# Tail of a fused attention and LoRA-MoE layer in raw Bass: releasing the transpose banks earlier, splitting the normalised activations from SBUF, and reordering the final PE and DVE work

A Trainium2 kernel in raw Bass, reviewed for correctness before it was run.

## The reference

~~~python
import numpy as np
import jax
import jax.numpy as jnp
def _softmax(x, axis=-1):
    return jax.nn.softmax(x, axis=axis)
def _gelu(x):
    return jax.nn.gelu(x, approximate=True)
def _silu(x):
    return jax.nn.silu(x)
def _sigmoid(x):
    return jax.nn.sigmoid(x)
def _layernorm(x, axis=-1, eps=1e-05):
    m = jnp.mean(x, axis=axis, keepdims=True)
    v = jnp.var(x, axis=axis, keepdims=True)
    return (x - m) / jnp.sqrt(v + eps)
def _scatter_add(tgt, idx, src, axis=0):
    return tgt.at[idx].add(src)
def _segment_sum(src, seg, n):
    return jax.ops.segment_sum(src, seg, n)
kernel_name = 'mk_seq_preln_d1_jaxref_r8_c68e51'
def setup_inputs(seed: int=0):
    np.random.seed(seed)
    _w = jnp.asarray
    def _L0_attn_setup():
        import jax, jax.numpy as jnp
        import numpy as np
        HIDDEN = 512
        HEAD_DIM = 128
        N_Q_HEADS = 32
        N_KV_HEADS = 8
        SLIDING_WINDOW = 128
        ROPE_THETA = 10000.0
        BATCH, SEQ = (1, 256)
        def _rope(t, pos):
            d = t.shape[-1]
            half = d // 2
            inv_freq = ROPE_THETA ** (-jnp.arange(half, dtype=jnp.float32) / half)
            ang = pos[:, None].astype(jnp.float32) * inv_freq[None, :]
            cos = jnp.cos(ang)[None, :, None, :]
            sin = jnp.sin(ang)[None, :, None, :]
            t1, t2 = (t[..., :half], t[..., half:])
            return jnp.concatenate([t1 * cos - t2 * sin, t1 * sin + t2 * cos], axis=-1)
        key = jax.random.key(seed)
        ks = jax.random.split(key, 5)
        w_scale = HIDDEN ** (-0.5)
        return {'x': jax.random.normal(ks[0], (BATCH, SEQ, HIDDEN), jnp.float32), 'wq': jax.random.normal(ks[1], (HIDDEN, N_Q_HEADS * HEAD_DIM), jnp.float32) * w_scale, 'wk': jax.random.normal(ks[2], (HIDDEN, N_KV_HEADS * HEAD_DIM), jnp.float32) * w_scale, 'wv': jax.random.normal(ks[3], (HIDDEN, N_KV_HEADS * HEAD_DIM), jnp.float32) * w_scale, 'wo': jax.random.normal(ks[4], (N_Q_HEADS * HEAD_DIM, HIDDEN), jnp.float32) * w_scale}
    _L0_attn_in = _L0_attn_setup()
    def _L0_ffn_setup():
        import jax, jax.numpy as jnp
        import numpy as np
        B, S, D, O, E, R = (4, 256, 512, 512, 8, 16)
        SCALING = 32.0 / 16.0
        MAX_THRESHOLD = 0.125
        key = jax.random.key(seed)
        ks = jax.random.split(key, 8)
        return {'x': jax.random.normal(ks[0], (B, S, D), jnp.float32), 'W_base': jax.random.normal(ks[1], (O, D), jnp.float32) * (1.0 / np.sqrt(D)), 'b_base': jax.random.normal(ks[2], (O,), jnp.float32) * 0.02, 'W_gate': jax.random.normal(ks[3], (E, D), jnp.float32) * (1.0 / np.sqrt(D)), 'W_thr': jax.random.normal(ks[4], (D,), jnp.float32) * (1.0 / np.sqrt(D)), 'b_thr': jax.random.normal(ks[5], (1,), jnp.float32) * 0.02, 'A_w': jax.random.normal(ks[6], (E, R, D), jnp.float32) * (1.0 / np.sqrt(D)), 'B_w': jax.random.normal(ks[7], (E, O, R), jnp.float32) * (1.0 / np.sqrt(R))}
    _L0_ffn_in = _L0_ffn_setup()
    _d = {'L0_attn_x': _L0_attn_in['x'], 'L0_attn_wq': _L0_attn_in['wq'], 'L0_attn_wk': _L0_attn_in['wk'], 'L0_attn_wv': _L0_attn_in['wv'], 'L0_attn_wo': _L0_attn_in['wo'], 'L0_ffn_W_base': _L0_ffn_in['W_base'], 'L0_ffn_b_base': _L0_ffn_in['b_base'], 'L0_ffn_W_gate': _L0_ffn_in['W_gate'], 'L0_ffn_W_thr': _L0_ffn_in['W_thr'], 'L0_ffn_b_thr': _L0_ffn_in['b_thr'], 'L0_ffn_A_w': _L0_ffn_in['A_w'], 'L0_ffn_B_w': _L0_ffn_in['B_w']}
    _x0 = _d['L0_attn_x']
    _d['L0_attn_x'] = jax.random.normal(jax.random.fold_in(jax.random.key(seed), 1), (2, 512, 512), dtype=_x0.dtype)
    del _x0
    return _d
def reference(L0_attn_x, L0_attn_wq, L0_attn_wk, L0_attn_wv, L0_attn_wo, L0_ffn_W_base, L0_ffn_b_base, L0_ffn_W_gate, L0_ffn_W_thr, L0_ffn_b_thr, L0_ffn_A_w, L0_ffn_B_w):
    def _L0_attn_ref(x, wq, wk, wv, wo):
        import jax, jax.numpy as jnp
        import numpy as np
        HIDDEN = 512
        HEAD_DIM = 128
        N_Q_HEADS = 32
        N_KV_HEADS = 8
        SLIDING_WINDOW = 128
        ROPE_THETA = 10000.0
        BATCH, SEQ = (1, 256)
        def _rope(t, pos):
            d = t.shape[-1]
            half = d // 2
            inv_freq = ROPE_THETA ** (-jnp.arange(half, dtype=jnp.float32) / half)
            ang = pos[:, None].astype(jnp.float32) * inv_freq[None, :]
            cos = jnp.cos(ang)[None, :, None, :]
            sin = jnp.sin(ang)[None, :, None, :]
            t1, t2 = (t[..., :half], t[..., half:])
            return jnp.concatenate([t1 * cos - t2 * sin, t1 * sin + t2 * cos], axis=-1)
        B, S, _ = x.shape
        G = N_Q_HEADS // N_KV_HEADS
        sm_scale = HEAD_DIM ** (-0.5)
        q = (x @ wq).reshape(B, S, N_Q_HEADS, HEAD_DIM)
        k = (x @ wk).reshape(B, S, N_KV_HEADS, HEAD_DIM)
        v = (x @ wv).reshape(B, S, N_KV_HEADS, HEAD_DIM)
        pos = jnp.arange(S)
        q = _rope(q, pos)
        k = _rope(k, pos)
        qg = q.reshape(B, S, N_KV_HEADS, G, HEAD_DIM)
        scores = jnp.einsum('bqhgd,bshd->bhgqs', qg, k) * sm_scale
        i = pos[:, None]
        j = pos[None, :]
        allowed = (j <= i) & (j > i - SLIDING_WINDOW)
        neg = jnp.finfo(scores.dtype).min
        scores = jnp.where(allowed[None, None, None], scores, neg)
        attn = jax.nn.softmax(scores, axis=-1)
        out = jnp.einsum('bhgqs,bshd->bqhgd', attn, v).reshape(B, S, N_Q_HEADS * HEAD_DIM)
        return out @ wo
    def _L0_ffn_ref(x, W_base, b_base, W_gate, W_thr, b_thr, A_w, B_w):
        import jax, jax.numpy as jnp
        import numpy as np
        B, S, D, O, E, R = (4, 256, 512, 512, 8, 16)
        SCALING = 32.0 / 16.0
        MAX_THRESHOLD = 0.125
        base = jnp.einsum('bsd,od->bso', x, W_base) + b_base
        xf = x.reshape(-1, D)
        gate = jax.nn.softmax(xf @ W_gate.T, axis=-1)
        thr = jax.nn.sigmoid(xf @ W_thr + b_thr[0]) * MAX_THRESHOLD
        adapted = gate - thr[:, None]
        selected = (adapted >= 0).astype(x.dtype)
        w = adapted * selected
        wsum = jnp.sum(w, axis=-1, keepdims=True)
        wsum = jnp.where(wsum == 0, jnp.ones_like(wsum), wsum)
        w = w / wsum
        h = jnp.einsum('nd,erd->ner', xf, A_w)
        moe = jnp.einsum('ner,ne,eor->no', h, w, B_w) * SCALING
        return base + moe.reshape(base.shape)
    x = L0_attn_x
    x = x + _L0_attn_ref(_layernorm(x, axis=-1), L0_attn_wq, L0_attn_wk, L0_attn_wv, L0_attn_wo)
    x = x + _L0_ffn_ref(_layernorm(x, axis=-1), L0_ffn_W_base, L0_ffn_b_base, L0_ffn_W_gate, L0_ffn_W_thr, L0_ffn_b_thr, L0_ffn_A_w, L0_ffn_B_w)
    return x
_drawn_inputs = setup_inputs
def setup_inputs(seed=0):
    import zlib
    import numpy as np
    out = dict(_drawn_inputs(seed))
    spreads = {}
    factors = {'L0_ffn_b_base': 5.8}
    for name, (base, spread) in spreads.items():
        noise = np.random.default_rng([zlib.crc32(name.encode()), seed]).standard_normal(out[name].shape)
        drawn = base * np.exp(spread * noise) if base else spread * noise
        out[name] = jnp.asarray(drawn.astype(out[name].dtype))
    for name, factor in factors.items():
        out[name] = (out[name] * factor).astype(out[name].dtype)
    return out
~~~

## The kernel before

This version passed the check below.

Parts that the change does not touch are left out, as marked.

~~~python
import numpy as np
import concourse.bass as bass
from concourse import mybir
from contextlib import ExitStack
F32 = mybir.dt.float32
F32R = mybir.dt.float32r
ALU = mybir.AluOpType
ACT = mybir.ActivationFunctionType
AX = mybir.AxisListType
BATCH, SEQ, HIDDEN = 2, 512, 512
HEADS, KV_HEADS, D = 32, 8, 128
PER_GROUP = HEADS // KV_HEADS
TOKENS = BATCH * SEQ
P = 128
KT = HIDDEN // P
QB = SEQ // P
BLOCKS = TOKENS // P
SM_SCALE = float(D) ** -0.5
MASKED = -1.0e38
LOWEST = -3.4e38
EPS = 1e-5
EXPERTS, RANK = 8, 16
ER = EXPERTS * RANK
GCOLS = ER + EXPERTS + 1
LORA_SCALING = 2.0
MAX_THRESHOLD = 0.125
PROJ_BEFORE = 6
PROJ_PER_GROUP = 12
# ... lines 29 to 42 left out
def pv_use(g, j, t):
    if j == 1 and t == 0:
        return 0 if isinstance(g, int) and g == 0 else g * 16 - 4
    return g * 16 + ((-10, 0, 2, 4)[j] + t)
def out_use(g, b):
    behind = isinstance(g, int) and g == KV_HEADS
    return g * 16 + (b - 8 + (b >= QB and not behind))
# ... lines 50 to 56 left out
def layer_kernel(nc, x, wq, wk, wv, wo, w_base, b_base, a_gate, b_thr, b_lora, cos_t, sin_t, band, eye, out):
    ctx = ExitStack()
    with ctx:
        def sb(name, shape, dt=F32):
            return ctx.enter_context(nc.sbuf_tensor(name, shape, dt))
        def bank(name):
            return ctx.enter_context(nc.psum_tensor(name, [P, 512], F32))
        def sem(name):
            return ctx.enter_context(nc.semaphore(name))
# ... lines 66 to 116 left out
        normed = probs[:, 1, :, :].rearrange("p (s a) b -> p s (a b)", s=4)
        def yT(b):
            return (rope_sin if b % 4 < 2 else rope_cos)[:, b % 2, :]
        result = k_rot
# ... lines 121 to 161 left out
        xT_hi_ready = sem("xT_hi_ready")
        xT_lo_ready = sem("xT_lo_ready")
        proj_done = sem("proj_done")
        proj_taken = sem("proj_taken")
# ... lines 166 to 187 left out
        oT_hi_ready = sem("oT_hi_ready")
        o_taken = sem("o_taken")
        constant_set = sem("constant_set")
        wb_in = sem("wb_in")
        lora_bias_in = sem("lora_bias_in")
        wb_hi_ready = sem("wb_hi_ready")
        wb_lo_ready = sem("wb_lo_ready")
        y_normed = sem("y_normed")
        yT_done = sem("yT_done")
        yT_ready = sem("yT_ready")
        yT_hi_ready = sem("yT_hi_ready")
        yT_lo_ready = sem("yT_lo_ready")
        bias_added = sem("bias_added")
        down_done = sem("down_done")
# ... lines 202 to 212 left out
        def ffn_bank(b):
            return tr_bank[b % 2] if b >= 6 else pj_bank[b % 2]
        block = ctx.enter_context(nc.Block())
        LAST = KV_HEADS - 1
        E = KV_HEADS
        TABLES = 3
        half = D // 2
        def cols(t):
            return slice(t * SEQ, (t + 1) * SEQ)
        def tok(b):
            return slice(b * P, (b + 1) * P)
        def split_keys(t):
# ... lines 225 to 233 left out
        def _(sp):
# ... lines 235 to 242 left out
            sp.dma_start(wq_raw[:, 0, :], wq[0]).then_inc(wq_in[0], 16)
            for b in range(QB, BLOCKS):
                load_x(b)
            sp.dma_start(cos_sb[:, :], cos_t[:, :]).then_inc(rope_tables_in, 16)
# ... lines 247 to 273 left out
            sp.dma_start(bb_sb[:, :], b_base[:, :]).then_inc(lora_bias_in, 16)
            for b in range(BLOCKS):
                sp.wait_ge(result_ready, b + 1)
                sp.dma_start(out[b], result[:, b % 2, :]).then_inc(out_stored[b % 2], 16)
            for s in range(2):
                sp.wait_ge(out_stored[s], 16 * (BLOCKS // 2))
        @block.tensor
        def _(pe):
# ... lines 282 to 285 left out
            def project(w_hi, w_lo, t, use, w_ready, w_count, in_bank=None):
                wait(pe, w_ready, w_count)
                wait(pe, proj_taken, use - 1)
                for c in range(KT):
                    w = slice(c * D, (c + 1) * D)
                    s = slice(t * SEQ, (t + 1) * SEQ)
                    mm = three(pj_bank[t if in_bank is None else in_bank % 2][:, :], (w_hi[:, w], w_lo[:, w]), (xT_hi[:, c, s], xT_lo[:, c, s]),
                               c == 0, c == KT - 1)
                mm.then_inc(proj_done, 1)
            def scores(g, j, p):
# ... lines 296 to 309 left out
            def transpose_probs(g, j, t):
                par = (j + 1) % 2
                wait(pe, (probs0_ready, probs1_ready)[t], g * PER_GROUP + j)
                for half in range(2):
# ... lines 314 to 317 left out
                    for slot, qb, col in parts:
                        mm = nc.tensor.transpose(tr_bank[half][:, slot * P:(slot + 1) * P],
                                                 probs[:, par, t * QB + qb, col:col + P], eye_sb[:, :])
                    mm.then_inc(trans_done, 1)
            def probs_v(g, j, t):
                use = pv_use(g, j, t)
                wait(pe, trans_taken, trans_use(g, j, t, 1) + 1)
                wait(pe, o_taken, use - 1)
                for i, (kb, slot) in enumerate(((0, 0), (2, 4), (1, 2))):
                    v = slice((t * QB + kb) * P, (t * QB + kb + 1) * P)
# ... lines 328 to 336 left out
            def out_projection(g, b):
                use = out_use(g, b)
                wait(pe, wo_lo_ready, g * PER_GROUP)
                if b % QB == 0:
                    wait(pe, o_taken, pv_use(g, 0, b // QB) + 1)
                if not (isinstance(g, int) and g == E and b < QB + 2):
                    wait(pe, o_taken, use - 1)
                for h in range(PER_GROUP):
                    mm = three(o_bank[out_bank(g, b)][:, :], (oT_hi[:, h, tok(b)], oT_lo[:, h, tok(b)]),
                               (wo_hi[:, h, :], wo_lo[:, h, :]), h == 0, h == PER_GROUP - 1)
                mm.then_inc(o_done, 1)
            def last_out_projection(b, h):
                pe.wait_ge(wo_lo_ready, LAST * PER_GROUP + h + 1)
                pe.wait_ge(o_taken, pv_use(*((LAST, h + 1) if h < 3 else (E, 0)), 0) + 1)
                if h == 0 and b < 2:
                    pe.wait_ge(proj_taken, q_proj_use(LAST, 2, 1) + 1)
                elif h == 0:
                    pe.wait_ge(scores_masked, 16 * KV_HEADS)
                mm = three(last_bank(b)[:, :], (oT_hi[:, h, tok(b)], oT_lo[:, h, tok(b)]),
                           (wo_hi[:, h, :], wo_lo[:, h, :]), h == 0, h == PER_GROUP - 1)
                if h == PER_GROUP - 1:
                    mm.then_inc(o_done, 1)
            def transpose_v(g, t):
# ... lines 360 to 362 left out
                for i in range(QB):
                    mm = nc.tensor.transpose(tr_bank[t][:, i * P:(i + 1) * P], vT[:, t, i * P:(i + 1) * P],
                                             eye_sb[:, :])
                mm.then_inc(trans_done, 1)
# ... lines 367 to 370 left out
            def transpose_x(b):
                pe.wait_ge(normed_ready, b + 1)
                wait(pe, xT_lo_ready, b - 3)
                for c in range(KT):
                    mm = nc.tensor.transpose(x_bank[b % 4][:, tok(c)], normed[:, b % 4, tok(c)], eye_sb[:, :])
                mm.then_inc(xT_done, 1)
            def first_projection(use):
                t = use // 3
                w = ((wk_hi, wk_lo, wk_lo_ready), (wq_hi, wq_lo, wq_lo_ready), (wv_hi, wv_lo, wv_lo_ready))[use % 3]
                pe.wait_ge(xT_lo_ready, QB * (t + 1))
                project(w[0], w[1], t, use, w[2], 1, use)
            for b in range(QB):
                transpose_x(b)
            first_projection(0)
            first_projection(1)
            for b in range(QB, BLOCKS):
                transpose_x(b)
            for use in (2, 3, 4):
# ... lines 389 to 430 left out
                    group_projection(g, j, 0, last)
                    if last and j == 3:
                        for h in (0, 1):
                            for b in (2, 3):
                                last_out_projection(b, h)
                    if before:
                        probs_v(g, j, 1)
                    group_projection(g, j, 1, last)
                    if j == 0 and not first:
                        transpose_v(g, 0)
                        transpose_v(g, 1)
                        for b in range(QB):
                            out_projection(g, b)
            groups(pe, steps)
            for t in range(BATCH):
                transpose_probs(E, 0, t)
                if t == 0:
                    for b in (0, 1):
                        last_out_projection(b, 2)
            for t in range(BATCH):
                probs_v(E, 0, t)
                if t == 0:
                    for b in (2, 3):
                        last_out_projection(b, 2)
            def transpose_y(b):
                pe.wait_ge(y_normed, b + 1)
                if b >= 2:
                    pe.wait_ge(yT_lo_ready, b - 1)
                else:
                    pe.wait_ge(trans_taken, trans_use(E, 0, 1, 1) + 1)
                for c in range(KT):
                    mm = nc.tensor.transpose(tr_bank[b % 2][:, tok(c)], normed[:, b % 4, tok(c)], eye_sb[:, :])
                mm.then_inc(yT_done, 1)
            def down_and_gate(b):
                pe.wait_ge(yT_ready, b + 1)
                if b % QB == 0:
                    pe.wait_ge(o_taken, out_use(E, 3) + 1)
                    wait(pe, lora_scaled, b // QB)
                i = b % QB
                for c in range(KT):
                    mm = nc.tensor.matmul(sc_bank[i // 2][:, (i % 2) * GCOLS:(i % 2 + 1) * GCOLS],
                                          yT(b)[:, tok(c)], ag_sb[:, c * GCOLS:(c + 1) * GCOLS],
                                          start=c == 0, stop=c == KT - 1)
                mm.then_inc(down_done, 1)
            def transpose_lora(t):
                pe.wait_ge(lora_scaled, t + 1)
                if t == 0:
                    pe.wait_ge(o_taken, out_use(E, 6) + 1)
                else:
                    pe.wait_ge(loraT_ready, t)
                for i in range(QB):
                    mm = nc.tensor.transpose(o_bank[0][:, tok(i)], lora_h[:, i, :], eye_sb[:, :])
                mm.then_inc(loraT_done, 1)
            def base(b):
                pe.wait_ge(wb_lo_ready, KT)
                pe.wait_ge(yT_lo_ready, b + 1)
                if b < 6:
                    wait(pe, result_ready, b - 1)
                for c in range(KT):
                    w = slice(c % 2 * HIDDEN, (c % 2 + 1) * HIDDEN)
                    three(ffn_bank(b)[:, :], (xT_hi[:, c, tok(b)], xT_lo[:, c, tok(b)]),
                          (wb_hi[c // 2][:, w], wb_lo[c // 2][:, w]), c == 0, False)
            def lora(b):
                pe.wait_ge(loraT_ready, b // QB + 1)
                nc.tensor.matmul(ffn_bank(b)[:, :], lora_hT[:, b % QB, :], bl_sb[:, :], start=False,
                                 stop=True).then_inc(ffn_done, 1)
            for b in range(QB):
                last_out_projection(b, 3)
            out_projection(E, QB)
            for i in range(QB):
                if i < QB - 1:
                    out_projection(E, QB + i + 1)
                transpose_y(i)
                if i >= 2:
                    down_and_gate(i - 2)
            down_and_gate(2)
            down_and_gate(3)
            pe.wait_ge(o_taken, out_use(E, 1) + 1)
            pe.wait_ge(lora_bias_in, 16 * 2)
            base(0)
            transpose_y(4)
            base(1)
            transpose_y(5)
            transpose_lora(0)
            lora(0)
            lora(1)
            transpose_y(6)
            base(2)
            lora(2)
            transpose_y(7)
            base(3)
            lora(3)
            for b in range(QB, BLOCKS):
                down_and_gate(b)
            for b in range(QB, BLOCKS):
                base(b)
            transpose_lora(1)
            for b in range(QB, BLOCKS):
                lora(b)
        @block.scalar
        def _(act):
            def copy(dst, src):
                return nc.scalar.activation(dst, src, ACT.Copy)
            def exp_pair(g, j, p):
                act.wait_ge(shift_ready, g * 16 + (4 * j + p + 1))
                for b in (2 * p, 2 * p + 1):
                    s = probs[:, j % 2, b, 0:P if b % QB == 0 else 2 * P]
                    last = nc.scalar.activation(s, s, ACT.Exp, bias=shift[:, j % 2, b:b + 1], scale=SM_SCALE,
                                                accum_out=row_sum[:, j % 2, b:b + 1])
                last.then_inc(exp_done, 1)
            def pT_split(g, j, t):
                wait(act, o_done, pv_use(g, j - 1, t) + 1 if j else pv_use(g - 1, 3, t) + 1)
                act.wait_ge(trans_done, trans_use(g, j, t, 0) + 1)
                copy(pT_hi[:, t, 0:4 * P], tr_bank[0][:, :]).then_inc(pT_hi_ready, 1)
                act.wait_ge(trans_done, trans_use(g, j, t, 1) + 1)
                copy(pT_hi[:, t, 4 * P:6 * P], tr_bank[1][:, P:3 * P]).then_inc(pT_hi_ready, 1)
            def swap(t, use, rope_use, bank_no=None):
                src = pj_bank[t if bank_no is None else bank_no]
                act.wait_ge(proj_done, use + 1)
                wait(act, rope_added, rope_use - 1)
                copy(rope_sin[0:half, t, :], src[half:D, :])
                copy(rope_sin[half:D, t, :], src[0:half, :]).then_inc(rope_swapped, 1)
            def k_swap(t, use, rope_use, bank_no=None):
                src = pj_bank[t if bank_no is None else bank_no]
                act.wait_ge(proj_done, use + 1)
                wait(act, k_added, rope_use - 1)
                copy(k_sin[0:half, t, :], src[half:D, :])
                copy(k_sin[half:D, t, :], src[0:half, :]).then_inc(k_swapped, 1)
            def k_split(t, count):
                act.wait_ge(k_added, count)
                copy(k_hi[:, cols(t)], k_rot[:, t, :]).then_inc(k_hi_ready, 1)
            def q_split(g, j, t):
                act.wait_ge(rope_added, q_rope_use(g, j, t) + 1)
                act.wait_ge(scores_done, g * 16 + (4 * j + 2 * t + 2))
                copy(q_hi[:, cols(t)], rope_cos[:, t, :]).then_inc(q_hi_ready, 1)
            def wo_split(g, j):
                for h in (2 * j - 4, 2 * j - 3):
                    act.wait_ge(wo_in[h % 2], (g * 2 + (h // 2 + 1)) * 16)
                    wait(act, o_done, out_use(g, 7) + 1)
                    copy(wo_hi[:, h, :], wo_raw[:, h % 2, :]).then_inc(wo_hi_ready, 1)
            def v_split(g):
                for t in range(BATCH):
                    act.wait_ge(trans_done, v_trans_use(g, t) + 1)
                    copy(v_last[:, t, :], tr_bank[t][:, 3 * P:])
                    copy(v_hi[:, split_keys(t)], tr_bank[t][:, 0:3 * P]).then_inc(v_hi_ready, 1)
            def o_split(g, j, t):
                act.wait_ge(o_done, pv_use(g, j, t) + 1)
                copy(oT_hi[:, (j - 1) % PER_GROUP, cols(t)], o_bank[t][:, :]).then_inc(oT_hi_ready, 1)
            def x_split(b):
                act.wait_ge(xT_done, b + 1)
                copy(xT_hi[:, :, tok(b)], x_bank[b % 4][:, :].rearrange("p (c n) -> p c n", c=KT))\
                    .then_inc(xT_hi_ready, 1)
            def first_q_split(t):
                act.wait_ge(rope_added, t + 1)
                copy(q_hi[:, cols(t)], rope_cos[:, t, :]).then_inc(q_hi_ready, 1)
            x_split(0)
            x_split(1)
            act.wait_ge(wk_in, 16)
            copy(wk_hi[:, :], wk_raw[:, :]).then_inc(wk_hi_ready, 1)
            x_split(2)
            x_split(3)
            act.wait_ge(wq_in[0], 16)
            copy(wq_hi[:, :], wq_raw[:, 0, :]).then_inc(wq_hi_ready, 1)
            act.wait_ge(wv_in, 16)
            copy(wv_hi[:, :], wv_raw[:, :]).then_inc(wv_hi_ready, 1)
            k_swap(0, 0, 0, 0)
            x_split(4)
# ... lines 598 to 605 left out
            act.wait_ge(wq_in[1], 16)
            copy(wq_hi[:, :], wq_raw[:, 1, :]).then_inc(wq_hi_ready, 1)
            k_split(1, 2)
            exp_pair(0, 0, 0)
            exp_pair(0, 0, 1)
            first_q_split(1)
            def steps(g, first, last):
                for j in range(PER_GROUP):
# ... lines 614 to 637 left out
                    if not (last and j >= 2):
                        act.wait_ge(wq_in[j % 2], (g * 2 + (j // 2 + 2)) * 16)
                        act.wait_ge(proj_done, q_proj_use(g, j, 1) + 1)
                        copy(wq_hi[:, :], wq_raw[:, j % 2, :]).then_inc(wq_hi_ready, 1)
                    if before:
                        o_split(g, j, 1)
                    if after:
                        q_split(g, j, 1)
                    if j == 2 and not last:
                        k_swap(0, k_proj_use(g, 0), k_rope_use(g + 1, 0))
                    if j == 0 and not first:
                        v_split(g)
                    if j == 0 and not last:
                        act.wait_ge(wk_in, (g + 2) * 16)
                        copy(wk_hi[:, :], wk_raw[:, :]).then_inc(wk_hi_ready, 1)
                    if j == 1 and not last:
                        act.wait_ge(wv_in, (g + 2) * 16)
                        copy(wv_hi[:, :], wv_raw[:, :]).then_inc(wv_hi_ready, 1)
                    if j >= 2 and not last:
                        wo_split(g, j)
                    if j == 2 and not last:
                        k_swap(1, k_proj_use(g, 1), k_rope_use(g + 1, 1))
            groups(act, steps)
            for t in range(BATCH):
                pT_split(E, 0, t)
            for t in range(BATCH):
                o_split(E, 0, t)
            act.wait_ge(wb_in, 16)
            for n in range(2):
                copy(wb_hi[n][:, :], wb_raw[:, n * TOKENS:(n + 1) * TOKENS]).then_inc(wb_hi_ready, 1)
            def y_split(b):
                act.wait_ge(yT_done, b + 1)
                wait(act, down_done, b - 3)
                copy(yT(b), tr_bank[b % 2][:, :]).then_inc(yT_ready, 1)
                copy(xT_hi[:, :, tok(b)], tr_bank[b % 2][:, :].rearrange("p (c n) -> p c n", c=KT))\
                    .then_inc(yT_hi_ready, 1)
            def gate_exp(t):
                act.wait_ge(logits_ready, t + 1)
                nc.scalar.activation(gexp[:, :, :], logit[:, :, :], ACT.Exp).then_inc(gexp_done, 1)
            def lora_copy(t):
                act.wait_ge(loraT_done, t + 1)
                wait(act, ffn_done, QB * t)
                copy(lora_hT, o_bank[0][:, :].rearrange("p (a b) -> p a b", a=QB)).then_inc(loraT_ready, 1)
            for b in range(QB):
                y_split(b)
            gate_exp(0)
            y_split(4)
            y_split(5)
            lora_copy(0)
            y_split(6)
            y_split(7)
            gate_exp(1)
            lora_copy(1)
        @block.gpsimd
        def _(pool):
            nc.gpsimd.memset(k_first[:, 0, :], 0.0).then_inc(constant_set, 1)
            nc.gpsimd.memset(minus_half[:, :], -0.5).then_inc(constant_set, 1)
            pool.wait_ge(constant_set, 2)
            def low(raw, hi, lo, hi_ready, count, lo_ready):
                pool.wait_ge(hi_ready, count)
                nc.gpsimd.tensor_tensor(lo, raw, hi.bitcast(F32), ALU.subtract).then_inc(lo_ready, 1)
            def wq_low(slot, count):
                low(wq_raw[:, slot, :], wq_hi[:, :], wq_lo[:, :], wq_hi_ready, count, wq_lo_ready)
# ... lines 701 to 707 left out
            def k_low(t, count):
                pool.wait_ge(k_hi_ready, count)
                nc.gpsimd.tensor_tensor(k_lo[:, cols(t)], k_rot[:, t, :], f32(k_hi[:, cols(t)]), ALU.subtract)
                nc.gpsimd.tensor_copy(k_first[:, t, :], k_rot[:, t, 0:P]).then_inc(k_lo_ready, 1)
            def k_rope(t, cos_use, rope_use):
# ... lines 713 to 762 left out
            groups(pool, steps)
            for b in range(BLOCKS):
                block_rstd(b, BLOCKS + b + 1)
                if b < KT:
                    w = slice(b * HIDDEN, (b + 1) * HIDDEN)
                    part = slice(b % 2 * HIDDEN, (b % 2 + 1) * HIDDEN)
                    low(wb_raw[:, w], wb_hi[b // 2][:, part], wb_lo[b // 2][:, part], wb_hi_ready, b // 2 + 1,
                        wb_lo_ready)
            pool.wait_ge(lora_bias_in, 16 * 2)
            for b in range(BLOCKS):
                pool.wait_ge(y_normed, b + 1)
                nc.gpsimd.tensor_tensor(resid[:, b, :], resid[:, b, :], bb_sb[:, :], ALU.add)\
                    .then_inc(bias_added, 1)
        @block.vector
        def _(dve):
            TT = nc.vector.tensor_tensor
# ... lines 779 to 806 left out
            def pT_low(g, j, t):
                n = g * 16 + (4 * j - 4 + 2 * t + 1)
                dve.wait_ge(pT_hi_ready, n)
                c = slice(0, 4 * P)
                TT(pT_lo[:, t, c], tr_bank[0][:, :], f32(pT_hi[:, t, c]), ALU.subtract).then_inc(trans_taken, 1)
                dve.wait_ge(pT_hi_ready, n + 1)
                nc.vector.tensor_copy(pT_last[:, t, :], tr_bank[1][:, 0:P])
                c = slice(4 * P, 6 * P)
                TT(pT_lo[:, t, c], tr_bank[1][:, P:3 * P], f32(pT_hi[:, t, c]), ALU.subtract)\
                    .then_inc(trans_taken, 1)
            def rope(dst, t, use, rope_use, bank_no=None):
                dve.wait_ge(rope_swapped, rope_use + 1)
                TT(dst[:, t, :], pj_bank[t if bank_no is None else bank_no][:, :], cos_sb[:, :], ALU.mult).then_inc(proj_taken, 1)
                TT(rope_sin[:, t, :], rope_sin[:, t, :], sin_sb[:, :], ALU.mult).then_inc(rope_scaled, 1)
            def k_cos(t, rope_use, bank_no=None):
                dve.wait_ge(k_swapped, rope_use + 1)
                TT(k_rot[:, t, :], pj_bank[t if bank_no is None else bank_no][:, :], cos_sb[:, :], ALU.mult)\
                    .then_inc(proj_taken, 1)
            def rope_add(dst, t, use, rope_use):
                dve.wait_ge(proj_taken, use + 1)
                dve.wait_ge(rope_scaled, rope_use + 1)
                TT(dst[:, t, :], dst[:, t, :], rope_sin[:, t, :], ALU.add).then_inc(rope_added, 1)
            def q_low(count, t):
                dve.wait_ge(q_hi_ready, count)
                TT(q_lo[:, cols(t)], rope_cos[:, t, :], f32(q_hi[:, cols(t)]), ALU.subtract).then_inc(q_lo_ready, 1)
            def o_low(g, j, t):
                dve.wait_ge(oT_hi_ready, g * 8 + (2 * j - 2 + t + 1))
                h = (j - 1) % PER_GROUP
                TT(oT_lo[:, h, cols(t)], o_bank[t][:, :], f32(oT_hi[:, h, cols(t)]), ALU.subtract)\
                    .then_inc(o_taken, 1)
            def v_low(g):
                for t in range(BATCH):
                    dve.wait_ge(v_hi_ready, 2 * g + (t + 1))
                    keys = split_keys(t)
                    TT(v_lo[:, keys], tr_bank[t][:, 0:3 * P], f32(v_hi[:, keys]), ALU.subtract)\
                        .then_inc(trans_taken, 1)
            def add_out(g, b):
                dve.wait_ge(o_done, out_use(g, b) + 1)
                src = last_bank(b) if isinstance(g, int) and g == E else o_bank[out_bank(g, b)]
                TT(resid[:, b, :], src[:, :], resid[:, b, :], ALU.add).then_inc(o_taken, 1)
            def v_copy(t, use, bank_no=None):
                dve.wait_ge(proj_done, use + 1)
                nc.vector.tensor_copy(vT[:, t, :], pj_bank[t if bank_no is None else bank_no][:, :]).then_inc(proj_taken, 1)
            lns = [0]
            def chain(ins):
                lns[0] += 1
                ins.then_inc(ln_step, 1)
                dve.wait_ge(ln_step, lns[0])
            def block_moments(b):
                chain(nc.vector.bn_stats(stats[:, b, :], resid[:, b, :]))
                nc.vector.bn_aggr(moments[:, b, :], stats[:, b, :]).then_inc(moments_ready, 1)
            def normalise_block(b, count, free, ready):
                dve.wait_ge(rstd_ready, count)
                wait(dve, free, b - 3)
                nc.vector.tensor_scalar(normed[:, b % 4, :], resid[:, b, :], moments[:, b, 0:1], rstd[:, b:b + 1],
                                        ALU.subtract, ALU.mult).then_inc(ready, 1)
            def xT_low(b, banks, hi_ready, lo_ready):
                dve.wait_ge(hi_ready, b + 1)
                TT(xT_lo[:, :, tok(b)], banks[b % len(banks)][:, :].rearrange("p (c n) -> p c n", c=KT),
                   f32(xT_hi[:, :, tok(b)]), ALU.subtract).then_inc(lo_ready, 1)
            def load_moments(b):
                dve.wait_ge(x_in[b], 16)
                block_moments(b)
            def normalise_x(b):
                normalise_block(b, b + 1, xT_done, normed_ready)
            def split_x(b):
                xT_low(b, x_bank, xT_hi_ready, xT_lo_ready)
            load_moments(0)
            load_moments(1)
            normalise_x(0)
            load_moments(2)
            normalise_x(1)
            load_moments(3)
            normalise_x(2)
            split_x(0)
            normalise_x(3)
            split_x(1)
            split_x(2)
            split_x(3)
            for b in range(QB, BLOCKS):
                load_moments(b)
            normalise_x(4)
            normalise_x(5)
            dve.wait_ge(rope_tables_in, 16 * 2)
            k_cos(0, 0, 0)
            normalise_x(6)
            normalise_x(7)
            split_x(4)
            split_x(5)
            rope(rope_cos, 0, 1, 0, 1)
            split_x(6)
            split_x(7)
            rope_add(rope_cos, 0, 1, 0)
            q_low(1, 0)
# ... lines 901 to 911 left out
            def steps(g, first, last):
                for j in range(PER_GROUP):
# ... lines 914 to 944 left out
                    if j == 1 and not first:
                        add_out(g, 4)
                        add_out(g, 5)
                    if after:
                        q_low(g * 8 + (2 * j + 3), 0)
# ... lines 950 to 953 left out
                    if j == 1 and not first:
                        add_out(g, 6)
                        add_out(g, 7)
                    if before:
                        o_low(g, j, 1)
# ... lines 959 to 961 left out
                    if j == 0 and not first:
                        v_low(g)
                        for b in range(QB):
                            add_out(g, b)
                    if j == 2 and not last:
                        k_cos(0, k_rope_use(g + 1, 0))
# ... lines 968 to 975 left out
            def gates(t):
# ... lines 977 to 983 left out
                nc.vector.tensor_scalar(z, z, bt_sb[:, 0:1], -1.0, ALU.add, ALU.mult)
                TT(logit[:, :, 0:EXPERTS], logit[:, :, 0:EXPERTS], gmax[:, :].unsqueeze(2).to_broadcast([P, QB, EXPERTS]),
                   ALU.subtract).then_inc(logits_ready, 1)
                dve.wait_ge(gexp_done, t + 1)
                e = gexp[:, :, 0:EXPERTS]
                chain(nc.vector.tensor_reduce(gsum[:, :], e, AX.X, ALU.add))
                chain(nc.vector.reciprocal(ginv[:, :], gsum[:, :]))
                chain(nc.vector.tensor_scalar(thr[:, :], gexp[:, :, EXPERTS], 1.0, None, ALU.add))
                chain(nc.vector.reciprocal(thr[:, :], thr[:, :]))
                chain(nc.vector.tensor_scalar(thr[:, :], thr[:, :], MAX_THRESHOLD, None, ALU.mult))
                def wide(a):
                    return a[:, :].unsqueeze(2).to_broadcast([P, QB, EXPERTS])
                chain(TT(gate[:, :, :], e, wide(ginv), ALU.mult))
                chain(TT(gate[:, :, :], gate[:, :, :], wide(thr), ALU.subtract))
                chain(nc.vector.tensor_scalar(gate[:, :, :], gate[:, :, :], 0.0, None, ALU.max))
                chain(nc.vector.tensor_reduce(gsum[:, :], gate[:, :, :], AX.X, ALU.add))
                chain(nc.vector.tensor_scalar(iszero[:, :], gsum[:, :], 0.0, None, ALU.is_equal))
                chain(TT(gsum[:, :], gsum[:, :], iszero[:, :], ALU.add))
                chain(nc.vector.reciprocal(ginv[:, :], gsum[:, :]))
                chain(nc.vector.tensor_scalar(ginv[:, :], ginv[:, :], LORA_SCALING, None, ALU.mult))
                chain(TT(gate[:, :, :], gate[:, :, :], wide(ginv), ALU.mult))
                wait(dve, loraT_done, t)
                for i in range(QB):
                    c0 = (i % 2) * GCOLS
                    last = TT(lora_h[:, i, :].rearrange("p (e r) -> p e r", e=EXPERTS),
                              sc_bank[i // 2][:, c0:c0 + ER].rearrange("p (e r) -> p e r", e=EXPERTS),
                              gate[:, i, :].unsqueeze(2).to_broadcast([P, EXPERTS, RANK]), ALU.mult)
                last.then_inc(lora_scaled, 1)
            def finish(b):
                dve.wait_ge(ffn_done, b + 1)
                dve.wait_ge(bias_added, b + 1)
                if b >= 2:
                    dve.wait_ge(out_stored[b % 2], 16 * (b // 2))
                TT(result[:, b % 2, :], ffn_bank(b)[:, :], resid[:, b, :], ALU.add).then_inc(result_ready, 1)
            for b in range(QB):
                add_out(E, b)
                dve.wait_ge(o_taken, out_use(E, b) + 1)
                block_moments(b)
            for b in range(QB):
                normalise_block(b, BLOCKS + b + 1, yT_done, y_normed)
                add_out(E, QB + b)
                dve.wait_ge(o_taken, out_use(E, QB + b) + 1)
                block_moments(QB + b)
                xT_low(b, tr_bank, yT_hi_ready, yT_lo_ready)
            for b in (4, 5):
                normalise_block(b, BLOCKS + b + 1, yT_done, y_normed)
            gates(0)
            xT_low(4, tr_bank, yT_hi_ready, yT_lo_ready)
            normalise_block(6, BLOCKS + 7, yT_done, y_normed)
            xT_low(5, tr_bank, yT_hi_ready, yT_lo_ready)
            normalise_block(7, BLOCKS + 8, yT_done, y_normed)
            finish(0)
            finish(1)
            xT_low(6, tr_bank, yT_hi_ready, yT_lo_ready)
            finish(2)
            xT_low(7, tr_bank, yT_hi_ready, yT_lo_ready)
            finish(3)
            gates(1)
            for b in range(QB, BLOCKS):
                finish(b)
def kernel(L0_attn_x, L0_attn_wq, L0_attn_wk, L0_attn_wv, L0_attn_wo, L0_ffn_W_base, L0_ffn_b_base, L0_ffn_W_gate,
           L0_ffn_W_thr, L0_ffn_b_thr, L0_ffn_A_w, L0_ffn_B_w):
    import concourse.bacc as bacc
    from concourse.bass_utils import run_bass_kernel_spmd
    def lay(a):
        return np.ascontiguousarray(a)
    def heads_first(w, heads):
        return lay(np.asarray(w).reshape(KT, P, heads, D).transpose(2, 1, 0, 3).reshape(heads, P, KT * D))
    def channel_tiles(w):
        w = np.asarray(w)
        return lay(w.reshape(KT, P, w.shape[1]).transpose(1, 0, 2).reshape(P, KT * w.shape[1]))
    inv_freq = np.float32(10000.0) ** (-np.arange(D // 2, dtype=np.float32) / np.float32(D // 2))
    angle = inv_freq.astype(np.float32)[:, None] * np.arange(SEQ, dtype=np.float32)[None, :]
    cos_t = np.concatenate([np.cos(angle), np.cos(angle)]).astype(np.float32)
    sin_t = np.concatenate([-np.sin(angle), np.sin(angle)]).astype(np.float32)
    i, jj = np.arange(P)[:, None], np.arange(P)[None, :]
    band = np.concatenate([np.where(jj > i, 0.0, MASKED), np.where(jj <= i, 0.0, MASKED)], axis=1).astype(np.float32)
    a_w = np.asarray(L0_ffn_A_w).reshape(ER, HIDDEN)
    a_gate = np.concatenate([a_w, np.asarray(L0_ffn_W_gate), np.asarray(L0_ffn_W_thr)[None, :]]).T
    ins = {
        "x": lay(np.asarray(L0_attn_x).reshape(BLOCKS, P, HIDDEN)),
        "wq": heads_first(L0_attn_wq, HEADS),
        "wk": heads_first(L0_attn_wk, KV_HEADS),
# ... lines 1067 to 1080 left out
    for name, a in ins.items():
        arrays[f"in_{name}"] = a
        args.append(nc.dram_tensor(f"in_{name}", a.shape, F32, kind="ExternalInput").ap())
    res = nc.dram_tensor("layer_out", (BLOCKS, P, HIDDEN), F32, kind="ExternalOutput").ap()
# ... lines 1085 to 1088 left out
~~~

## The change

The change shortens the tail of the layer after attention. A transposed block of the second layer norm now leaves PSUM in one ScalarE copy to `yT(b)`. The hi/lo split reads that SBUF copy, so PE may refill a transpose bank as soon as the copy is done. VectorE starts normalising block 0 before the last residual adds. PE pulls `down_and_gate(4)` forward and interleaves the last `base` and `lora` matmuls.

~~~diff
--- before.py
+++ after.py
@@ -454,9 +454,9 @@
                         last_out_projection(b, 2)
             def transpose_y(b):
                 pe.wait_ge(y_normed, b + 1)
                 if b >= 2:
-                    pe.wait_ge(yT_lo_ready, b - 1)
+                    pe.wait_ge(yT_ready, b - 1)
                 else:
                     pe.wait_ge(trans_taken, trans_use(E, 0, 1, 1) + 1)
                 for c in range(KT):
                     mm = nc.tensor.transpose(tr_bank[b % 2][:, tok(c)], normed[:, b % 4, tok(c)], eye_sb[:, :])
@@ -511,23 +511,27 @@
             transpose_y(4)
             base(1)
             transpose_y(5)
             transpose_lora(0)
+            down_and_gate(4)
             lora(0)
             lora(1)
             transpose_y(6)
             base(2)
             lora(2)
             transpose_y(7)
             base(3)
             lora(3)
-            for b in range(QB, BLOCKS):
+            for b in range(QB + 1, BLOCKS):
                 down_and_gate(b)
-            for b in range(QB, BLOCKS):
-                base(b)
+            base(4)
+            base(5)
             transpose_lora(1)
-            for b in range(QB, BLOCKS):
+            base(6)
+            for b in (4, 5, 6):
                 lora(b)
+            base(7)
+            lora(7)
         @block.scalar
         def _(act):
             def copy(dst, src):
                 return nc.scalar.activation(dst, src, ACT.Copy)
@@ -667,11 +671,12 @@
                 copy(wb_hi[n][:, :], wb_raw[:, n * TOKENS:(n + 1) * TOKENS]).then_inc(wb_hi_ready, 1)
             def y_split(b):
                 act.wait_ge(yT_done, b + 1)
                 wait(act, down_done, b - 3)
+                wait(act, yT_lo_ready, b - 3)
                 copy(yT(b), tr_bank[b % 2][:, :]).then_inc(yT_ready, 1)
-                copy(xT_hi[:, :, tok(b)], tr_bank[b % 2][:, :].rearrange("p (c n) -> p c n", c=KT))\
-                    .then_inc(yT_hi_ready, 1)
+                act.wait_ge(yT_ready, b + 1)
+                copy(xT_hi[:, :, tok(b)], yT(b).rearrange("p (c n) -> p c n", c=KT)).then_inc(yT_hi_ready, 1)
             def gate_exp(t):
                 act.wait_ge(logits_ready, t + 1)
                 nc.scalar.activation(gexp[:, :, :], logit[:, :, :], ACT.Exp).then_inc(gexp_done, 1)
             def lora_copy(t):
@@ -859,19 +864,21 @@
                 dve.wait_ge(rstd_ready, count)
                 wait(dve, free, b - 3)
                 nc.vector.tensor_scalar(normed[:, b % 4, :], resid[:, b, :], moments[:, b, 0:1], rstd[:, b:b + 1],
                                         ALU.subtract, ALU.mult).then_inc(ready, 1)
-            def xT_low(b, banks, hi_ready, lo_ready):
-                dve.wait_ge(hi_ready, b + 1)
-                TT(xT_lo[:, :, tok(b)], banks[b % len(banks)][:, :].rearrange("p (c n) -> p c n", c=KT),
-                   f32(xT_hi[:, :, tok(b)]), ALU.subtract).then_inc(lo_ready, 1)
+            def split_x(b):
+                dve.wait_ge(xT_hi_ready, b + 1)
+                TT(xT_lo[:, :, tok(b)], x_bank[b % 4][:, :].rearrange("p (c n) -> p c n", c=KT),
+                   f32(xT_hi[:, :, tok(b)]), ALU.subtract).then_inc(xT_lo_ready, 1)
+            def yT_low(b):
+                dve.wait_ge(yT_hi_ready, b + 1)
+                TT(xT_lo[:, :, tok(b)], yT(b).rearrange("p (c n) -> p c n", c=KT), f32(xT_hi[:, :, tok(b)]),
+                   ALU.subtract).then_inc(yT_lo_ready, 1)
             def load_moments(b):
                 dve.wait_ge(x_in[b], 16)
                 block_moments(b)
             def normalise_x(b):
                 normalise_block(b, b + 1, xT_done, normed_ready)
-            def split_x(b):
-                xT_low(b, x_bank, xT_hi_ready, xT_lo_ready)
             load_moments(0)
             load_moments(1)
             normalise_x(0)
             load_moments(2)
@@ -1014,30 +1021,28 @@
                 dve.wait_ge(bias_added, b + 1)
                 if b >= 2:
                     dve.wait_ge(out_stored[b % 2], 16 * (b // 2))
                 TT(result[:, b % 2, :], ffn_bank(b)[:, :], resid[:, b, :], ALU.add).then_inc(result_ready, 1)
-            for b in range(QB):
+            for b in range(BLOCKS):
+                if 3 <= b < 7:
+                    normalise_block(b - 3, BLOCKS + b - 2, yT_done, y_normed)
                 add_out(E, b)
+                if b >= 4:
+                    yT_low(b - 4)
                 dve.wait_ge(o_taken, out_use(E, b) + 1)
                 block_moments(b)
-            for b in range(QB):
-                normalise_block(b, BLOCKS + b + 1, yT_done, y_normed)
-                add_out(E, QB + b)
-                dve.wait_ge(o_taken, out_use(E, QB + b) + 1)
-                block_moments(QB + b)
-                xT_low(b, tr_bank, yT_hi_ready, yT_lo_ready)
             for b in (4, 5):
                 normalise_block(b, BLOCKS + b + 1, yT_done, y_normed)
             gates(0)
-            xT_low(4, tr_bank, yT_hi_ready, yT_lo_ready)
+            yT_low(4)
             normalise_block(6, BLOCKS + 7, yT_done, y_normed)
-            xT_low(5, tr_bank, yT_hi_ready, yT_lo_ready)
+            yT_low(5)
             normalise_block(7, BLOCKS + 8, yT_done, y_normed)
             finish(0)
             finish(1)
-            xT_low(6, tr_bank, yT_hi_ready, yT_lo_ready)
+            yT_low(6)
             finish(2)
-            xT_low(7, tr_bank, yT_hi_ready, yT_lo_ready)
+            yT_low(7)
             finish(3)
             gates(1)
             for b in range(QB, BLOCKS):
                 finish(b)
~~~

## The check

The check is the build for the chip, then a run in the instruction-level simulator with its race detector on. The run must end, and the outputs must be finite and agree with the reference within bounds. The ways it can end:

A. it passes
B. a data race: two accesses to the same memory (SBUF, PSUM or DRAM) that nothing orders, a PSUM bank conflict among them
C. a semaphore race: a wait that different increments can meet, or an increment or clear that is not ordered with a wait and can change what the wait sees
D. deadlock or hang: instructions wait on each other for ever, whether the build finds the cycle, the simulator stops, or the run times out
E. NaN or inf turns up in an output or on the way
F. wrong values: finite, but they differ from the reference by more than the check allows
G. a read of memory that was never written or still holds another tile's data, or an access out of bounds
H. the build refuses the kernel: no space, an operand or instruction that the hardware rules do not allow, or a check of the builder such as low-precision accumulation
I. the chip stops the program with an error

## The review, before the run

**Transpose banks.** PE writes `tr_bank[b % 2]` in `transpose_y(b)`. The only reader left is ACT's `copy(yT(b), tr_bank[b % 2][:, :]).then_inc(yT_ready, 1)`, because the hi copy and `yT_low` now read `yT(b)`. The wait `pe.wait_ge(yT_ready, b - 1)` means the copy of block b-2, the previous user of that bank, has finished. `base(6)` and `base(7)` reuse these banks after `yT_lo_ready` reaches 7 and 8. That implies the ACT copies of blocks 6 and 7 are done. Safe.

**yT slots.** There are four: `rope_sin[:, 0/1]` and `rope_cos[:, 0/1]`, reused every four blocks. Before writing block b, block b-4 must be finished with by three readers:
- PE is covered by `wait(act, down_done, b - 3)`.
- DVE is covered by the new `wait(act, yT_lo_ready, b - 3)`.
- ACT's own hi copy precedes that low, so it is covered too.

For b=4 both waits are for 1, and for b=7 both are for 4. The read after write inside ACT is guarded by `act.wait_ge(yT_ready, b + 1)`. DVE waits on `yT_hi_ready`, which follows that wait, so it sees both `yT(b)` and `xT_hi`.

**DVE order.** The loop runs add 0, 1, 2 with moments. Then come normalise 0, add 3; normalise 1, add 4, low 0; normalise 2, add 5, low 1; normalise 3, add 6, low 2; add 7, low 3. The count `BLOCKS + b - 2` for block b-3 equals 8 + block + 1, as before. Moments still come in order, 9 to 16.

**Deadlock, first half.**
- `out_use(E, b)` is 120+b, so `out_projection(E, 6)` needs `o_taken` 125, which is add 4. `out_projection(E, 7)` needs 126, which is add 5.
- Low 1 needs `transpose_y(1)`, which sits behind projection 6; add 4 is already done.
- Low 2 sits behind projection 7; add 5 is already done.
- Low 3 needs `transpose_y(3)`, behind `down_and_gate(0)`, which needs `o_taken` 124 and `yT_ready` 1. Both are available.
- Normalise 1 now comes before add 4. It needs Pool's `block_rstd(1)`, behind the first `wb` low, hence ACT's `wb_hi` copy and `wb_in`. The SP waits for that load are not shown. A dependence on add 4, or on DVE work after it, would close a cycle, which is implausible for a weight load.

**Deadlock, second half.**
- `down_and_gate(4)` needs `lora_scaled` 1, already awaited by `transpose_lora(0)`, and `yT_ready` 5. ACT reaches `y_split(4)` after `gate_exp(0)` with `down_done` and `yT_lo_ready` at 1 or more.
- `y_split(6)` and `y_split(7)` need lows 2 and 3, done in the DVE loop before `gates(0)`.
- `base(4)` and `base(5)` need `result_ready` 3 and 4.
- `base(6)` needs low 6, which precedes `finish(2)`.
- `gates(1)` needs the later down products, issued before `base(4)`.
- `lora(4)` follows `transpose_lora(1)` and `lora_copy(1)`, whose `ffn_done` 4 is met.

**PSUM groups.** `base(4)`, `base(5)` and `base(6)` stay open in `pj_bank[0]`, `pj_bank[1]` and `tr_bank[0]`, each a separate bank. The LoRA transpose uses `o_bank[0]`. `down_and_gate(4)` starts in `sc_bank[0]` only after DVE has read it through `lora_scaled`. `ffn_done` and `down_done` still rise in block order.

**Other buffers.** `normed` aliases `probs[:, 1]`. DVE has passed the final `pT_low` calls, which follow PE's transposes of that half, before normalise 0. Reuse from block 4 keeps the `yT_done` wait. Pool adds the bias to `resid` only after `y_normed`.

**Operands and numerics.** `yT(b)` has 512 columns, and the rearrange gives [128, 4, 128], matching `xT_hi[:, :, tok(b)]`. The fp32 values equal those that were in PSUM, so hi and lo are unchanged. Both SBUF inputs of `yT_low` span the same partitions; by the Trainium skill's VectorE page, only inputs starting in different quadrants bring the hang hazard. `split_x` keeps the old `x_bank[b % 4]` indexing.

Least trust: the four-slot `yT` reuse in `y_split`, now with three readers, and next the hidden SP wait before the `wb` load.

Chances: A 93%, B 2.5%, C 0.5%, D 2%, E 0.3%, F 0.7%, G 0.4%, H 0.5%, I 0.1%.

Forecast: A.

## The result

The version passed the check.

## An earlier try

An earlier version of this change failed with a data race:

~~~text
PsumBankConflict: PSUM bank conflict (core 0): DVE READ(tr0) and the earlier Activation READ(tr0) both use PSUM bank 4, partitions 0-31, and nothing orders them: the earlier instruction is Activation instruction #812 and engine DVE is only synchronized with Activation instructions through #811. Two engines may not access one 2048-byte PSUM bank within the same 32-partition quadrant at the same time, reads included and whether or not their bytes overlap (here partitions 0-127 on Activation and 0-127 on DVE): the bank is one single-ported RAM per partition and the hardware does not arbitrate. On trn2 the NEFF runs to completion and NRT reports TRAINIUM_NC_ERROR_TYPE_PSUM_COLLISION (NRT_EXEC_COMPLETED_WITH_ERR, code 1004), a colliding read can return corrupted data and a colliding Activation or DVE write is mostly dropped; measured for every pairing of a PE write, an Activation read or write and a DVE read or write in one block, clean across quadrants and across banks. Order the two with a semaphore wait, or put them on different banks. (neuron-cc's scheduler fences such pairs, in a pass concourse does not run; Tile serializes the accesses to each PSUM bank.)
[cut]
~~~

From that version to this one:

~~~diff
--- before.py
+++ after.py
@@ -449,19 +449,18 @@
                         last_out_projection(b, 2)
             for t in range(BATCH):
                 probs_v(E, 0, t)
                 if t == 0:
                     for b in (2, 3):
                         last_out_projection(b, 2)
             def transpose_y(b):
                 pe.wait_ge(y_normed, b + 1)
                 if b >= 2:
-                    pe.wait_ge(yT_lo_ready, b - 1)
                     pe.wait_ge(yT_ready, b - 1)
                 else:
                     pe.wait_ge(trans_taken, trans_use(E, 0, 1, 1) + 1)
                 for c in range(KT):
                     mm = nc.tensor.transpose(tr_bank[b % 2][:, tok(c)], normed[:, b % 4, tok(c)], eye_sb[:, :])
                 mm.then_inc(yT_done, 1)
             def down_and_gate(b):
                 pe.wait_ge(yT_ready, b + 1)
                 if b % QB == 0:
@@ -667,21 +666,22 @@
                 pT_split(E, 0, t)
             for t in range(BATCH):
                 o_split(E, 0, t)
             act.wait_ge(wb_in, 16)
             for n in range(2):
                 copy(wb_hi[n][:, :], wb_raw[:, n * TOKENS:(n + 1) * TOKENS]).then_inc(wb_hi_ready, 1)
             def y_split(b):
                 act.wait_ge(yT_done, b + 1)
                 wait(act, down_done, b - 3)
-                copy(xT_hi[:, :, tok(b)], tr_bank[b % 2][:, :].rearrange("p (c n) -> p c n", c=KT))\
-                    .then_inc(yT_hi_ready, 1)
+                wait(act, yT_lo_ready, b - 3)
                 copy(yT(b), tr_bank[b % 2][:, :]).then_inc(yT_ready, 1)
+                act.wait_ge(yT_ready, b + 1)
+                copy(xT_hi[:, :, tok(b)], yT(b).rearrange("p (c n) -> p c n", c=KT)).then_inc(yT_hi_ready, 1)
             def gate_exp(t):
                 act.wait_ge(logits_ready, t + 1)
                 nc.scalar.activation(gexp[:, :, :], logit[:, :, :], ACT.Exp).then_inc(gexp_done, 1)
             def lora_copy(t):
                 act.wait_ge(loraT_done, t + 1)
                 wait(act, ffn_done, QB * t)
                 copy(lora_hT, o_bank[0][:, :].rearrange("p (a b) -> p a b", a=QB)).then_inc(loraT_ready, 1)
             for b in range(QB):
                 y_split(b)
@@ -859,29 +859,31 @@
                 dve.wait_ge(ln_step, lns[0])
             def block_moments(b):
                 chain(nc.vector.bn_stats(stats[:, b, :], resid[:, b, :]))
                 nc.vector.bn_aggr(moments[:, b, :], stats[:, b, :]).then_inc(moments_ready, 1)
             def normalise_block(b, count, free, ready):
                 dve.wait_ge(rstd_ready, count)
                 wait(dve, free, b - 3)
                 nc.vector.tensor_scalar(normed[:, b % 4, :], resid[:, b, :], moments[:, b, 0:1], rstd[:, b:b + 1],
                                         ALU.subtract, ALU.mult).then_inc(ready, 1)
-            def xT_low(b, banks, hi_ready, lo_ready):
-                dve.wait_ge(hi_ready, b + 1)
-                TT(xT_lo[:, :, tok(b)], banks[b % len(banks)][:, :].rearrange("p (c n) -> p c n", c=KT),
-                   f32(xT_hi[:, :, tok(b)]), ALU.subtract).then_inc(lo_ready, 1)
+            def split_x(b):
+                dve.wait_ge(xT_hi_ready, b + 1)
+                TT(xT_lo[:, :, tok(b)], x_bank[b % 4][:, :].rearrange("p (c n) -> p c n", c=KT),
+                   f32(xT_hi[:, :, tok(b)]), ALU.subtract).then_inc(xT_lo_ready, 1)
+            def yT_low(b):
+                dve.wait_ge(yT_hi_ready, b + 1)
+                TT(xT_lo[:, :, tok(b)], yT(b).rearrange("p (c n) -> p c n", c=KT), f32(xT_hi[:, :, tok(b)]),
+                   ALU.subtract).then_inc(yT_lo_ready, 1)
             def load_moments(b):
                 dve.wait_ge(x_in[b], 16)
                 block_moments(b)
             def normalise_x(b):
                 normalise_block(b, b + 1, xT_done, normed_ready)
-            def split_x(b):
-                xT_low(b, x_bank, xT_hi_ready, xT_lo_ready)
             load_moments(0)
             load_moments(1)
             normalise_x(0)
             load_moments(2)
             normalise_x(1)
             load_moments(3)
             normalise_x(2)
             split_x(0)
             normalise_x(3)
@@ -1019,33 +1021,33 @@
                 dve.wait_ge(bias_added, b + 1)
                 if b >= 2:
                     dve.wait_ge(out_stored[b % 2], 16 * (b // 2))
                 TT(result[:, b % 2, :], ffn_bank(b)[:, :], resid[:, b, :], ALU.add).then_inc(result_ready, 1)
             for b in range(BLOCKS):
                 if 3 <= b < 7:
                     normalise_block(b - 3, BLOCKS + b - 2, yT_done, y_normed)
                 add_out(E, b)
                 if b >= 4:
-                    xT_low(b - 4, tr_bank, yT_hi_ready, yT_lo_ready)
+                    yT_low(b - 4)
                 dve.wait_ge(o_taken, out_use(E, b) + 1)
                 block_moments(b)
             for b in (4, 5):
                 normalise_block(b, BLOCKS + b + 1, yT_done, y_normed)
             gates(0)
-            xT_low(4, tr_bank, yT_hi_ready, yT_lo_ready)
+            yT_low(4)
             normalise_block(6, BLOCKS + 7, yT_done, y_normed)
-            xT_low(5, tr_bank, yT_hi_ready, yT_lo_ready)
+            yT_low(5)
             normalise_block(7, BLOCKS + 8, yT_done, y_normed)
             finish(0)
             finish(1)
-            xT_low(6, tr_bank, yT_hi_ready, yT_lo_ready)
+            yT_low(6)
             finish(2)
-            xT_low(7, tr_bank, yT_hi_ready, yT_lo_ready)
+            yT_low(7)
             finish(3)
             gates(1)
             for b in range(QB, BLOCKS):
                 finish(b)
 def kernel(L0_attn_x, L0_attn_wq, L0_attn_wk, L0_attn_wv, L0_attn_wo, L0_ffn_W_base, L0_ffn_b_base, L0_ffn_W_gate,
            L0_ffn_W_thr, L0_ffn_b_thr, L0_ffn_A_w, L0_ffn_B_w):
     import concourse.bacc as bacc
     from concourse.bass_utils import run_bass_kernel_spmd
     def lay(a):
~~~

## Which parts matter

Each of these was run through the same check:

- the change without its part at lines 458 to 458 (from `pe.wait_ge(yT_lo_ready, b - 1)`) of the kernel before: passed the check
- the change without its part at lines 671 to 673 (from `copy(yT(b), tr_bank[b % 2][:, :]).then_inc(yT_ready, 1)`) of the kernel before: passed the check

## Why

**The earlier try decides the central point.** There, ACT copied `xT_hi` out of `tr_bank[b % 2]` first and raised `yT_hi_ready`. It then read the same bank again for `yT(b)`. DVE's `xT_low` waited only for `yT_hi_ready` and read the bank too. The message says this: "engine DVE is only synchronized with Activation instructions through #811", while #812 also reads tr0. By code order, #811 fits the hi copy and #812 the copy to `yT(b)`. PE's waits were not at fault, since that version held both `yT_lo_ready` and `yT_ready`.

The passing version removes the meeting. `yT_low` reads `yT(b)` and the hi copy reads `yT(b)`, so for each transposed block ACT has one read of the bank and DVE none. The kernel before was safe by another route. Its copy to `yT(b)` came first and `yT_hi_ready` sat on the second read, so DVE's wait covered both.

**Refilling a transpose bank.** `pe.wait_ge(yT_ready, b - 1)` asks for the copy of block b-2, the bank's last read. With this part left out, PE keeps the stricter `yT_lo_ready` wait, and the kernel still passed. The new wait is therefore a relaxation, not a repair.

The other run put back the old ACT split, whose hi copy reads the bank after `yT_ready` has risen. It also passed. The likely reason is DVE's order:
- Normalise 2 follows low 0, and normalise 3 follows low 1.
- Normalise 4 and 5 follow low 3.
- Normalise 6 follows low 4, and normalise 7 follows low 5.

So `pe.wait_ge(y_normed, b + 1)` already implies that DVE has waited for the hi copy of block b-2. Moving a normalise ahead of that low would remove this cover; not run.

**The four `yT` slots.** Block b overwrites block b-4. `wait(act, down_done, b - 3)` covers PE's reads and `wait(act, yT_lo_ready, b - 3)` covers DVE's. For b = 4 both ask for 1, and for b = 7 both ask for 4. The DVE order above also places low b-4 ahead of normalise b. The left-out part begins at line 671, which the change itself leaves as it was, so the part most likely took in the `yT_lo_ready` wait inserted just before that line. If so, the check passes without that wait, because the DVE order gives the same cover.

**ACT reading its own write.** `act.wait_ge(yT_ready, b + 1)` sits between the copy to `yT(b)` and the hi copy that reads it. Nothing shown ran the new copies without it.

**No cycle in the first half.** On PE, `transpose_y(1)` stands behind `out_projection(E, 6)`, which asks for `o_taken` 125, the count after add 4. `transpose_y(2)` stands behind `out_projection(E, 7)`, which asks for 126, after add 5. On DVE, low 1 follows add 5 and low 2 follows add 6. A low 2 placed before add 5 would wait on a transpose that waits on add 5; not run.

**No cycle in the second half.** `down_and_gate(4)` follows `transpose_lora(0)`, which already waited for `lora_scaled` 1. It then needs `yT_ready` 5, and `transpose_y(4)` stands earlier on PE. The down products for blocks 5 to 7 come before `base(4)` and `transpose_lora(1)`, so `gates(1)` can run.

**Open accumulation groups.** `base(4)`, `base(5)` and `base(6)` stay open in `pj_bank[0]`, `pj_bank[1]` and `tr_bank[0]`. While they are open, no other group starts in their banks. `base(6)` asks for `yT_lo_ready` 7, which implies that the ACT copy of block 6 has left `tr_bank[0]`. `lora` still runs in block order, so `ffn_done` keeps its meaning.

**Numbers.** The fp32 copy in `yT(b)` holds the values the bank held, so subtracting `f32(xT_hi)` gives the same low part.

The runs do not test the PE reorder or the DVE loop separately.

## On a chip

No chip run is shown. The Trainium skill's PSUM page says a bank collision between two engines ends with status 1004 and mostly wrong reads, so keeping the engines' accesses to a transpose bank ordered matters on silicon too. Nothing shown tells whether the chip rounds the hi copies as the simulator does, or whether the reorder saves time.

## The review in hindsight

The forecast was right. The deciding step was "The only reader left is ACT's `copy(yT(b), tr_bank[b % 2][:, :]).then_inc(yT_ready, 1)`". That is the property the earlier try lacked: nothing ordered DVE's read of the bank against ACT's second read. The review counted readers per bank before looking at waits, and that order of work finds the fault.

One thing was left unsaid, though the review's argument stands without it. The review rested the bank release on `yT_ready` alone and put least trust in the `yT` slots. It listed DVE's order, but did not notice that low b-2 always precedes normalise b. That makes `pe.wait_ge(y_normed, b + 1)` a second guard for the bank and, as to DVE's reads, for the slots. The run with the old ACT split passed although its hi copy comes after `yT_ready`, which the review's argument would not have predicted.

The doubt about the SP wait before the `wb` load was fair, and the pass closed it.

## What to carry to other kernels

When a PSUM bank is to be released earlier, list every read of it on every engine, and check that the semaphore a second engine waits on is raised by the completion of the last of the first engine's reads, or that its waits imply that completion. Two unordered reads from different engines in one bank and quadrant are a conflict too, as the earlier try showed. Moving the second consumer to an SBUF copy removes the pairing, but that copy's slots then need their own check before reuse. Follow indirect orders through another engine's program order as well, since a wait that looks essential may have a second guard. That is no reason to drop the wait, because a reorder on the other engine removes the guard.
